# A change to a kernel

A Trainium2 kernel in raw Bass. Each change is traced through the code before it is run; then its result is given, and at the end why.

## The inputs

From the reference program:

~~~python
kernel_name = 'mk_recurrent_d1_jaxref_r8_ce7b84'
~~~

The reference program's inputs, by name, type and shape:

~~~text
L0_attn_x: float32 [8, 512, 128]
L0_attn_A: float32 [64, 64]
L0_attn_dt_A: float32 []
L0_attn_B_w: float32 [64, 128]
L0_attn_B_b: float32 [64]
L0_attn_C_w: float32 [64, 128]
L0_attn_C_b: float32 [64]
L0_attn_D_w: float32 [128, 64]
L0_attn_D_b: float32 [128]
L0_attn_conv_w: float32 [128, 1, 3]
L0_attn_conv_b: float32 [128]
L0_attn_gate_w: float32 [256, 128]
L0_attn_gate_b: float32 [256]
L0_attn_ln_in_g: float32 [128]
L0_attn_ln_in_b: float32 [128]
L0_attn_ln_st_g: float32 [64]
L0_attn_ln_st_b: float32 [64]
L0_ffn_ln_gamma: float32 [128]
L0_ffn_ln_beta: float32 [128]
L0_ffn_abel_w: float32 [128, 128]
L0_ffn_abel_b: float32 [128]
L0_ffn_moe_gate_w: float32 [128, 8]
L0_ffn_moe_gate_b: float32 [8]
L0_ffn_ew1: float32 [8, 128, 256]
L0_ffn_eb1: float32 [8, 256]
L0_ffn_ew2: float32 [8, 256, 128]
L0_ffn_eb2: float32 [8, 128]
L0_ffn_gens: float32 [3, 128, 128]
L0_ffn_gc_w: float32 [256, 1]
L0_ffn_gc_b: float32 [1]
~~~

## The kernel

This version passes the check below. Parts that the changes do not touch are left out, as marked.

~~~python
from contextlib import ExitStack
import concourse.bass as bass
from concourse import mybir
ALU = mybir.AluOpType
ACT = mybir.ActivationFunctionType
AX_X = mybir.AxisListType.X
F32 = mybir.dt.float32
BF16 = mybir.dt.bfloat16
F32R = mybir.dt.float32r
P = 128
EPS = 1e-5
SCALE_STEPS = 5
TAYLOR = 10
UNROLL = 8
SEG = 16
ROUNDS = 6
TOLERANCE = 3e-5
ds = bass.ds
RSQRT_MAGIC = float(0x5F3759DF)
RSQRT_FACTOR = -27.0 / 1024.0
def build(nc, I, out):
    NB, T, H = I["L0_attn_x"].shape
    S = I["L0_attn_A"].shape[0]
    E, _, F = I["L0_ffn_ew1"].shape
    NROT = I["L0_ffn_gens"].shape[0]
    K = F // P
    SUB = T // P
    NS = NB * SUB
    L = T // SEG
    assert NB * SEG == P and L % UNROLL == 0 and S == 64
    assert H == P and T % P == 0 and F % P == 0 and NROT + 1 == 4 and SUB == 4 and E == 8
    with ExitStack() as ctx:
        sems = {}
        def sem(name):
            if name not in sems:
                sems[name] = ctx.enter_context(nc.semaphore(name))
            return sems[name]
        def sb(name, shape, dt=F32):
            return ctx.enter_context(nc.sbuf_tensor(name, shape, dt))
        banks = [ctx.enter_context(nc.psum_tensor(f"bank{i}", [P, 512], F32)) for i in range(8)]
# ... lines 41 to 102 left out
        X = sb("X", [P, NS, P])
# ... lines 104 to 111 left out
        late = sb("late", [P, 2 * L * S])
        Wst = late[:, 0:L * S].rearrange("p (k n) -> p k n", n=S)
        CT = late[:, L * S:2 * L * S].rearrange("p (k n) -> p k n", n=P)
        Rho = sb("Rho", [P, L + 1])
        hT = sb("hT", [P, 2, K, T])
        pulled = sb("pulled", [P, SUB, P])
# ... lines 118 to 121 left out
        XE, XT, EX, ET = (ex[:, i * 512:(i + 1) * 512].rearrange("p (m n) -> p m n", m=4) for i in range(4))
# ... lines 123 to 126 left out
        def buf(i):
            return fx[:, i * 512:(i + 1) * 512].rearrange("p (s h) -> p s h", s=SUB)
# ... lines 129 to 133 left out
        N_W = 19
# ... lines 135 to 144 left out
        def per_expert(ap):
            return ap.unsqueeze(2).broadcast_to([P, NS, E])
        def split_product(pe, o, a, b, start=True, stop=True):
            pe.matmul(o, a[0], b[0], start=start, stop=False)
            pe.matmul(o, a[0], b[1], start=False, stop=False)
            return pe.matmul(o, a[1], b[0], start=False, stop=stop)
        def conv_tile(n):
            return xaT[:, n, :].rearrange("p (k n) -> p k n", k=SUB)
        with nc.Block() as front:
            @front.sync
            def _(sp):
                def load(dst, src, name="weights_loaded"):
                    sp.dma_start(dst, src).then_inc(sem(name), 16)
                def as_col(name):
                    return I[name].rearrange("(p a) -> p a", a=1)
                load(gens, I["L0_ffn_gens"].rearrange("m p n -> p m n"), "expm_loaded")
                load(A_in, I["L0_attn_A"], "expm_loaded")
                load(dt_row, I["L0_attn_dt_A"], "expm_loaded")
                load(gate_w[:, :, :], I["L0_attn_gate_w"].rearrange("(j p) h -> p j h", p=P), "matrices_loaded")
                load(BC_w[:, 0, :], I["L0_attn_B_w"], "matrices_loaded")
                load(BC_w[:, 1, :], I["L0_attn_C_w"], "matrices_loaded")
                load(D_w[:, 0, :], I["L0_attn_D_w"], "matrices_loaded")
                load(D_w[:, 1, :], I["L0_attn_D_w"], "matrices_loaded")
                load(ew2[:, :, :, :], I["L0_ffn_ew2"].rearrange("e (k p) d -> p e k d", p=P), "ew2_loaded")
                load(col["ln_in_g"], as_col("L0_attn_ln_in_g"))
                load(col["ln_in_b"], as_col("L0_attn_ln_in_b"))
                load(col["conv_b"], as_col("L0_attn_conv_b"))
                load(conv_w, I["L0_attn_conv_w"].rearrange("h a k -> h (a k)"))
                load(col["gate_b_in"], I["L0_attn_gate_b"][P:2 * P].rearrange("(p a) -> p a", a=1))
                load(col["ln_gamma"], as_col("L0_ffn_ln_gamma"))
                load(col["ln_beta"], as_col("L0_ffn_ln_beta"))
                load(col["B_b"][0:S], as_col("L0_attn_B_b"))
                for half in (slice(0, S), slice(S, P)):
                    load(col["ln_st_g"][half], as_col("L0_attn_ln_st_g"))
                    load(col["ln_st_b"][half], as_col("L0_attn_ln_st_b"))
                    load(C_b_col[half], as_col("L0_attn_C_b"))
                load(eb2[:, :], I["L0_ffn_eb2"])
                load(eb1_rows[:, :], I["L0_ffn_eb1"].rearrange("e (k p) -> (e k) p", p=P))
                load(gc_w_row, I["L0_ffn_gc_w"].rearrange("p a -> a p"))
                load(mgb_row, I["L0_ffn_moe_gate_b"].rearrange("(a p) -> a p", a=1))
                load(gc_b_row, I["L0_ffn_gc_b"].rearrange("(a p) -> a p", a=1))
                for i in range(3):
                    load(bias_in[i:i + 1, 0, :], I["L0_ffn_abel_b"].rearrange("(a p) -> a p", a=1), "biases_loaded")
                    load(bias_in[i:i + 1, 1, :], I["L0_attn_D_b"].rearrange("(a p) -> a p", a=1), "biases_loaded")
                    load(bias_in[i:i + 1, 2, :], I["L0_attn_gate_b"][0:P].rearrange("(a p) -> a p", a=1), "biases_loaded")
                load(abel_in[:, :], I["L0_ffn_abel_w"], "small_loaded")
                load(router_w[:, :], I["L0_ffn_moe_gate_w"], "small_loaded")
                load(ew1_in[:, :, :], I["L0_ffn_ew1"].rearrange("e d f -> d e f"), "ew1_loaded")
# ... lines 193 to 212 left out
                def split(high, low, value):
                    pool.tensor_copy(high, value).then_inc(sem("split_high"), 1)
                    parts.append(high)
                    pool.wait_ge(sem("split_high"), len(parts))
                    pool.tensor_tensor(low, value, high.bitcast(F32), ALU.subtract).then_inc(sem("split"), 1)
                def split_tile(n):
                    pool.wait_ge(sem("zT_used"), n + 1)
                    split(xf[:, 0, n, :], xf[:, 1, n, :], gi[:, n, :])
# ... lines 221 to 224 left out
                def bias_step(ins):
                    bias_steps.append(ins)
                    ins.then_inc(sem("bias_parts"), 1)
                    pool.wait_ge(sem("bias_parts"), len(bias_steps))
                def own(i, shape):
                    return ident[0:3, i:i + 1].unsqueeze(2).broadcast_to([3] + shape)
# ... lines 231 to 261 left out
            def _(pe):
                def z_transposes(n):
                    pe.wait_ge(sem("z_ready"), n + 1)
                    if n >= 2:
                        pe.wait_ge(sem("zT_used"), n - 1)
                    for s in range(SUB):
                        t = pe.transpose(banks[7 * (n % 2)][:, s * P:(s + 1) * P], zbuf[:, n % 2, s, :], ident[:, :])
                    t.then_inc(sem("zT"), 1)
                def ew2_transposes(q):
                    if q == 0:
                        pe.wait_ge(sem("ew2_loaded"), 16)
                    for i in range(4):
                        t = pe.transpose(banks[3 + q][:, i * P:(i + 1) * P], ew2[:, 2 * q + i // K, i % K, :], ident[:, :])
                    t.then_inc(sem("ew2_T"), 1)
                def gate_in(i):
                    pe.wait_ge(sem("conv"), i + 1)
                    if i < 2:
                        pe.wait_ge(sem("ew2T_copied"), i + 1)
                    else:
                        pe.wait_ge(sem("gate_read"), i - 1)
                    pe.matmul(banks[3 + i % 2][:, :], gate_wT[:, 1, :], xaT[:, conv_order[i], :], start=True, stop=True).then_inc(sem("gate_in"), 1)
                def tokens_product(bank, src, w, i, name):
                    g = group_order[i]
                    for k in range(8):
                        x = src[:, 2 * g + k // 4, (k % 4) * P:(k % 4 + 1) * P]
                        t = pe.matmul(banks[bank][:, k * S:(k + 1) * S], x, w, start=True, stop=True)
                    t.then_inc(sem(name), 1)
                def B_product(i):
                    pe.wait_ge(sem("gated"), min(2 * i + 3, NB))
                    if i >= 2:
                        pe.wait_ge(sem("B_copied"), i - 1)
                    elif i == 0:
                        pe.wait_ge(sem("ew2T_copied"), 3)
                        pe.wait_ge(sem("B_centred"), 1)
                    tokens_product(5 * (1 - i % 2), gi, B_wT[:, :], i, "B_proj")
                def ew2_rotation(q):
                    if q >= 2:
                        pe.wait_ge(sem("ew2r_ready"), q - 1)
                    for i in range(4 * q, 4 * q + 4):
                        t = pe.matmul(banks[1 + q % 2][:, (i % 4) * P:(i % 4 + 1) * P], ew2T[:, i // K, i % K, :], Rall[:, :], start=True, stop=True)
                    t.then_inc(sem("ew2_rotated"), 1)
                def router(n):
                    if n == 0:
                        pe.wait_ge(sem("small_loaded"), 32)
                        pe.wait_ge(sem("ew2T_copied"), 4)
                    pe.wait_ge(sem("zT_used"), n + 1)
                    for q in range(n * SUB, (n + 1) * SUB):
                        x = gi[:, n, (q % SUB) * P:(q % SUB + 1) * P]
                        t = pe.matmul(banks[6][:, q * E:(q + 1) * E], x, router_w[:, :], start=True, stop=True)
                    t.then_inc(sem("router"), 1)
# ... lines 312 to 346 left out
                for k in range(SCALE_STEPS):
# ... lines 348 to 359 left out
                    elif k == 3:
                        z_transposes(7)
                    else:
                        gate_in(0)
                    if k == 1:
# ... lines 365 to 399 left out
                for n in range(NB):
                    if n < 2:
                        pe.wait_ge(sem("gate_read"), NB)
                    else:
                        pe.wait_ge(sem("wdT_copied"), n - 1)
                    for s in range(SUB):
# ... lines 406 to 408 left out
            def _(act):
                xr = I["L0_attn_x"].rearrange("b (q k) h -> (b q) k h", k=L)
                for i in range(4):
                    part = slice(i * NS // 4, (i + 1) * NS // 4)
                    act.dma_start(X[:, part, :], xr[:, part, :]).then_inc(sem("x_loaded"), 16)
                def ew2_copy(q):
                    act.wait_ge(sem("ew2_T"), q + 1)
                    act.copy(ew2T[:, 2 * q:2 * q + 2, :, :], banks[3 + q][:, :].rearrange("p (e k f) -> p e k f", e=2, k=K)).then_inc(sem("ew2T_copied"), 1)
                def affine(n):
                    act.wait_ge(sem("zT"), n + 1)
                    z = banks[7 * (n % 2)][:, :]
                    act.activation(xpad[:, n * SUB + 1:(n + 1) * SUB + 1, :], z.rearrange("p (k n) -> p k n", k=SUB), ACT.Identity,
                                   bias=col["ln_in_b"], scale=col["ln_in_g"]).then_inc(sem("affine"), 1)
                    act.activation(gi[:, n, :], z, ACT.Identity, bias=col["ln_beta"], scale=col["ln_gamma"]).then_inc(sem("zT_used"), 1)
                def conv_centre(i):
                    n = conv_order[i]
                    act.wait_ge(sem("affine"), n + 1)
                    act.activation(conv_tile(n), xpad[:, n * SUB + 1:(n + 1) * SUB + 1, :], ACT.Identity, bias=col["conv_b"], scale=conv_w1)\
                       .then_inc(sem("conv_centre"), 1)
                def gate(i):
                    act.wait_ge(sem("router"), conv_order[i] + 1)
                    act.wait_ge(sem("split"), conv_order[i] + 2)
                    act.wait_ge(sem("gate_in"), i + 1)
                    act.activation(gi[:, conv_order[i], :], banks[3 + i % 2][:, :], ACT.Tanh, scale=0.5, bias=half_gate_b).then_inc(sem("gate_read"), 1)
                def rotated_copy(q):
                    act.wait_ge(sem("ew2_rotated"), q + 1)
                    act.copy(ew2[:, 2 * q:2 * q + 2, :, :], banks[1 + q % 2][:, :].rearrange("p (e k f) -> p e k f", e=2, k=K))\
                       .then_inc(sem("ew2r_ready"), 1)
# ... lines 437 to 460 left out
                for k in range(SCALE_STEPS + 1):
                    if k == 0:
                        act.wait_ge(sem("exp_T"), 1)
                    else:
                        act.wait_ge(sem("square_T"), k)
                    act.copy(ET[:, :, :], banks[2][:, :].rearrange("p (m n) -> p m n", m=4)).then_inc(sem("squared_T"), 1)
# ... lines 467 to 503 left out
            def _(dve):
                steps = {"norm_step": 0, "matrix_step": 0, "routing_step": 0}
                def step(ins, name):
                    steps[name] += 1
                    ins.then_inc(sem(name), 1)
                    dve.wait_ge(sem(name), steps[name])
                def stats(n):
                    if n % 2 == 0:
                        dve.wait_ge(sem("x_loaded"), 64)
                    for s in range(SUB):
                        t = dve.bn_stats(st[:, n * SUB + s, :], X[:, n * SUB + s, :])
                    t.then_inc(sem("stats"), 1)
                def z_tile(n):
                    if n >= 2:
                        dve.wait_ge(sem("zT"), n - 1)
                    for s in range(SUB):
                        q = n * SUB + s
                        t = dve.tensor_scalar(zbuf[:, n % 2, s, :], X[:, q, :], rz[:, q:q + 1], nmz[:, q:q + 1], ALU.mult, ALU.add)
                    t.then_inc(sem("z_ready"), 1)
                def conv(*tiles):
                    for i in tiles:
# ... lines 525 to 528 left out
                        elif n == 0:
                            dve.wait_ge(sem("edges"), 4)
                        else:
                            dve.wait_ge(sem("affine"), n + 2)
                        o = conv_tile(n)
# ... lines 534 to 541 left out
                def gated(i):
                    n = conv_order[i]
                    dve.wait_ge(sem("gate_read"), i + 1)
                    dve.scalar_tensor_tensor(out=gi[:, n, :], in0=gi[:, n, :], scalar=1.0, in1=xaT[:, n, :], op0=ALU.add, op1=ALU.mult).then_inc(sem("gated"), 1)
                def B_copy(i):
                    g = group_order[i]
                    dve.wait_ge(sem("B_proj"), i + 1)
                    dve.tensor_tensor(Dv[:, g * 8:g * 8 + 8, :], banks[5 * (1 - i % 2)][:, :].rearrange("p (k n) -> p k n", n=S),
                                      bias_all[:, 2, :].unsqueeze(1).broadcast_to([P, 8, S]), ALU.add).then_inc(sem("B_copied"), 1)
                def norm_statistics(part):
                    if part == 0:
                        dve.wait_ge(sem("stats"), NB)
                        dve.tensor_tensor(mean, st[:, :, 1], st[:, :, 4], ALU.add)
# ... lines 555 to 559 left out
                        dve.scalar_tensor_tensor(out=var, in0=tmp2, scalar=0.25, in1=var, op0=ALU.mult, op1=ALU.add).then_inc(sem("var_ready"), 1)
                    elif part == 1:
                        dve.wait_ge(sem("std_ready"), 1)
                        step(dve.reciprocal(r1, tmp), "norm_step")
                        step(dve.tensor_tensor(tmp2, r1, r1, ALU.mult), "norm_step")
                        dve.tensor_tensor(tmp2, tmp2, var, ALU.mult).then_inc(sem("var_ready"), 1)
                        dve.scalar_tensor_tensor(out=nm1, in0=mean, scalar=-1.0, in1=r1, op0=ALU.mult, op1=ALU.mult)
                    else:
                        dve.wait_ge(sem("std_ready"), 2)
                        step(dve.reciprocal(rz, tmp), "norm_step")
# ... lines 570 to 591 left out
                for k in range(TAYLOR - 1, 0, -1):
# ... lines 593 to 597 left out
                    elif k == 2:
                        z_tile(0)
                    else:
                        z_tile(1)
                    dve.wait_ge(sem("taylor_product"), TAYLOR - k)
# ... lines 603 to 608 left out
                for k in range(SCALE_STEPS):
# ... lines 610 to 613 left out
                    elif k == 3:
                        z_tile(7)
                    else:
                        conv(0)
                    dve.wait_ge(sem("square_T"), k + 1)
# ... lines 619 to 637 left out
                dve.wait_ge(sem("scan_bias"), 1)
                dve.tensor_copy(Mrep[:, :, :], banks[7][:, 2 * S:4 * S].rearrange("p (c n) -> p c n", c=2))
                dve.tensor_copy(bias_all[:, 0:2, :], banks[7][:, 0:2 * S].rearrange("p (c n) -> p c n", c=2)).then_inc(sem("bias_copied"), 1)
                gated(1)
                conv(5)
                dve.wait_ge(sem("bias_copied"), 1)
                dve.tensor_tensor(bias_all[:, 2, :], bias_all[:, 0, :], bias_all[:, 1, :], ALU.add).then_inc(sem("bias_sum"), 1)
                gated(2)
                conv(6, 7)
                for i in range(3, NB):
                    gated(i)
                dve.wait_ge(sem("bias_sum"), 1)
                dve.tensor_scalar(bias_all[:, 1, :], bias_all[:, 1, :], first_col[:, :], None, ALU.mult).then_inc(sem("first_bias"), 1)
                def largest(logits, m, r, onehot):
                    step(dve.tensor_reduce(m, logits, AX_X, ALU.max), "routing_step")
                    step(dve.tensor_tensor(onehot, logits, per_expert(m), ALU.is_equal), "routing_step")
                    step(dve.tensor_tensor(onehot, onehot, rank[:, :, :], ALU.mult), "routing_step")
                    step(dve.tensor_reduce(r, onehot, AX_X, ALU.max), "routing_step")
                    step(dve.tensor_tensor(onehot, rank[:, :, :], per_expert(r), ALU.is_equal), "routing_step")
                dve.wait_ge(sem("router"), NB)
                dve.wait_ge(sem("rank_ready"), 1)
                step(dve.tensor_tensor(lg, banks[6][:, 0:NS * E].rearrange("p (s e) -> p s e", s=NS),
                                       mgb_all.unsqueeze(1).broadcast_to([P, NS, E]), ALU.add), "routing_step")
                B_copy(0)
                largest(lg, m1, r_1, oh1)
                B_copy(1)
                step(dve.scalar_tensor_tensor(out=wd[:, :, :], in0=oh1, scalar=-3e38, in1=lg, op0=ALU.mult, op1=ALU.add), "routing_step")
                largest(wd[:, :, :], m2, r_2, oh2[:, :, :])
                dve.tensor_tensor(w1, m1, m2, ALU.subtract).then_inc(sem("margin"), 1)
                B_copy(2)
                B_copy(3)
                dve.wait_ge(sem("margin_tanh"), 1)
                dve.tensor_scalar(w1, tw, 0.5, 0.5, ALU.mult, ALU.add)
                step(dve.tensor_scalar(w2, tw, -0.5, 0.5, ALU.mult, ALU.add), "routing_step")
                dve.tensor_tensor(oh1, oh1, per_expert(w1), ALU.mult)
                step(dve.tensor_tensor(oh2[:, :, :], oh2[:, :, :], per_expert(w2), ALU.mult), "routing_step")
                dve.tensor_tensor(wd[:, :, :], oh1, oh2[:, :, :], ALU.add).then_inc(sem("weights"), 1)
                dve.wait_ge(sem("B_copied"), 4)
                dve.wait_ge(sem("first_bias"), 1)
                dve.tensor_tensor(Dv[:, 0, :], Dv[:, 0, :], bias_all[:, 1, :], ALU.subtract)
        FFN_ROUNDS = 4
        TILE_STEPS = FFN_ROUNDS * L // NB
        TPR = NB // FFN_ROUNDS
        assert (ROUNDS - FFN_ROUNDS) * L // UNROLL == NB
        assert TILE_STEPS % UNROLL == 0 and TILE_STEPS == 2 * E
        ring = sb("ring", [P, UNROLL, S])
        rs = sb("rs", [P, UNROLL])
        wT = sb("wT", [P, S])
        qv = sb("qv", [P, 6])
        q_now, y_steps, z_steps = qv[:, 0:1], [qv[:, 1:2], qv[:, 2:3]], [qv[:, 3:4], qv[:, 4:5], qv[:, 5:6]]
        sqj = sb("sqj", [P, S])
        d_now = sb("d_now", [P, 2, S])
        ends = sb("ends", [P, 2, S])
        start_now = sb("start_now", [P, S])
        start_old = sb("start_old", [P, S])
        drift = sb("drift", [P, 1])
        drift1 = sb("drift1", [1, 1])
        agreed = sb("agreed", [1, 1], mybir.dt.int32)
        HALF = UNROLL // 2
        PER = L + 1
        psY, psS, psF = banks[0][:, 0:S], banks[0][:, S:3 * S], banks[0][0:1, 3 * S:3 * S + P]
        last = ring[:, UNROLL - 1, :]
        def rsqrt(dve, y_out, count, during=lambda i: None):
            q = q_now
            y0, y1 = y_steps
            z0, z1, z2 = z_steps
            I32 = mybir.dt.int32
            def step(ins, i):
                ins.then_inc(sem(f"root_{i}"), 1)
                during(i)
                dve.wait_ge(sem(f"root_{i}"), count)
            step(dve.tensor_scalar(y0.bitcast(I32), q.bitcast(I32), -0.5, RSQRT_MAGIC, ALU.mult, ALU.add), 1)
            step(dve.scalar_tensor_tensor(out=z0, in0=y0, scalar=y0, in1=q, op0=ALU.mult, op1=ALU.mult), 2)
            step(dve.scalar_tensor_tensor(out=z1, in0=z0, scalar=-10.0 / 3.0, in1=z0, op0=ALU.add, op1=ALU.mult), 3)
            step(dve.scalar_tensor_tensor(out=y1, in0=z1, scalar=5.0, in1=y0, op0=ALU.add, op1=ALU.mult), 4)
            step(dve.scalar_tensor_tensor(out=z2, in0=y1, scalar=y1, in1=q, op0=ALU.mult, op1=ALU.mult), 5)
            step(dve.scalar_tensor_tensor(out=y_out, in0=z2, scalar=-64.0 / 3.0, in1=y1, op0=ALU.add, op1=ALU.mult), 6)
        def vector_steps(dve, r, k0, count, store, between=None):
            for i in range(count):
                k = k0 + i
                u = i % UNROLL
                turn = r * PER + k + 1
                prev = ring[:, (u - 1) % UNROLL, :]
                dve.wait_ge(sem("state"), turn)
                dve.tensor_tensor_reduce(sqj[:, :], prev, prev, 1.0 / S, EPS, ALU.mult, ALU.add, q_now).then_inc(sem("norm"), 1)
                dve.transpose(wT[:, :], prev).then_inc(sem("state_T"), 1)
                if between:
                    between(i)
                dve.wait_ge(sem("norm"), turn)
                if store and u % HALF == 0:
                    dve.wait_ge(sem("stored"), (r - FFN_ROUNDS) * (2 * L // HALF) + (k0 // HALF) * 2 + 2 * (i // HALF) + 2)
                def during(j):
                    if j == 1:
                        dve.tensor_copy(d_now[:, u % 2, :], Dv[:, ds(k, 1), :].squeeze(1))
                rsqrt(dve, rs[:, u:u + 1], turn, during)
                dve.wait_ge(sem("product"), turn)
                dve.scalar_tensor_tensor(out=ring[:, u, :], in0=psY, scalar=rs[:, u:u + 1], in1=d_now[:, u % 2, :],
                                         op0=ALU.mult, op1=ALU.add).then_inc(sem("state"), 1)
        def vector_boundary(dve, r, store):
            dve.wait_ge(sem("state"), r * PER + L + 1)
            dve.tensor_tensor_reduce(sqj[:, :], last, last, 1.0 / S, EPS, ALU.mult, ALU.add, q_now).then_inc(sem("norm"), 1)
            dve.tensor_copy(ends[:, 0, :], last)
            dve.tensor_copy(start_old[:, :], start_now[:, :])
            dve.wait_ge(sem("norm"), r * PER + L + 1)
            rsqrt(dve, Rho[:, L:L + 1], r * PER + L + 1)
            dve.tensor_scalar(ends[:, 1, :], last, Rho[:, L:L + 1], None, ALU.mult).then_inc(sem("state_T"), 1)
            dve.wait_ge(sem("product"), r * PER + L + 1)
            if store:
                dve.wait_ge(sem("stored"), (r + 1 - FFN_ROUNDS) * (2 * L // HALF) + 4)
            dve.tensor_copy(start_now[:, :], psS[:, S:2 * S]).then_inc(sem("new_start"), 1)
            dve.tensor_copy(last, psS[:, 0:S]).then_inc(sem("state"), 1)
        def tensor_step(pe, n):
            pe.wait_ge(sem("state_T"), n + 1)
            pe.sem_inc(sem("tick"), 1)
            for c in range(2):
                for a in range(4):
                    q = slice(32 * a, 32 * a + 32)
                    t = pe.matmul(psY[q], wT[q, 32 * c:32 * c + 32], Mrep[q, c, :], start=(c == 0), stop=(c == 1))
            t.then_inc(sem("product"), 1)
        def tensor_boundary(pe, r):
            pe.wait_ge(sem("state_T"), r * PER + L + 1)
            pe.matmul(psS, shift[:, :], ends[:, :, :].rearrange("p a s -> p (a s)"), start=True, stop=True).then_inc(sem("product"), 1)
        def vector_round(dve, r):
            peeled = isinstance(r, int)
            if peeled:
                def between(i):
                    if 3 <= i <= 3 + SUB:
                        vector_mix(dve, NB, i - 3)
                vector_steps(dve, r, 0, UNROLL, True, between)
            with dve.Fori(1 if peeled else 0, L // UNROLL) as j:
                vector_steps(dve, r, j * UNROLL, UNROLL, True)
            vector_boundary(dve, r, True)
        def tensor_round(pe, r, with_C=False):
            with pe.Fori(0, L // UNROLL) as j:
                for u in range(UNROLL):
                    tensor_step(pe, r * PER + j * UNROLL + u)
                    if with_C and u == 0:
                        n = (r - FFN_ROUNDS) * (L // UNROLL) + j
                        pe.wait_ge(sem("CT_copied"), n + 1)
                        pe.matmul(bE[0][:, :], C_wT[:, :, :].rearrange("p a n -> p (a n)"), xaT[:, ds(n, 1), :].squeeze(1), start=True, stop=True)\
                          .then_inc(sem("C_proj"), 1)
            tensor_boundary(pe, r)
        def pool_round(pool, r):
            with pool.Fori(0, L // UNROLL) as j:
                for h in range(2):
                    at = j * UNROLL + h * HALF
                    part = slice(h * HALF, (h + 1) * HALF)
                    pool.wait_ge(sem("state"), r * PER + j * UNROLL + (h + 1) * HALF + 1)
                    pool.tensor_copy(Wst[:, ds(at, HALF), :], ring[:, part, :]).then_inc(sem("stored"), 1)
                    pool.tensor_copy(Rho[:, ds(at, HALF)], rs[:, part]).then_inc(sem("stored"), 1)
        def rounds(eng, one_round):
            extra = {"with_C": True} if one_round is tensor_round else {}
            one_round(eng, FFN_ROUNDS, **extra)
            with eng.Fori(FFN_ROUNDS + 1, ROUNDS) as r:
                one_round(eng, r, **extra)
            if one_round is vector_round:
                eng.wait_ge(sem("new_start"), ROUNDS)
                eng.tensor_tensor(sqj[:, :], start_now[:, :], start_old[:, :], ALU.subtract).then_inc(sem("drift"), 1)
                eng.wait_ge(sem("drift"), 1)
                eng.tensor_reduce(drift[:, 0:1], sqj[:, :], AX_X, ALU.max, apply_absolute_value=True).then_inc(sem("drift_col"), 1)
                eng.wait_ge(sem("drift_row"), 1)
                eng.tensor_reduce(drift1[:, 0:1], psF, AX_X, ALU.max).then_inc(sem("drift"), 1)
                eng.wait_ge(sem("drift"), 2)
                eng.tensor_scalar(agreed[:, :], drift1[:, 0:1], TOLERANCE / abs(RSQRT_FACTOR), None, ALU.is_le).then_inc(sem("agreed"), 1)
            if one_round is tensor_round:
                eng.wait_ge(sem("drift_col"), 1)
                eng.transpose(psF, drift[:, 0:1], ident[:, :]).then_inc(sem("drift_row"), 1)
            eng.wait_ge(sem("agreed"), 1)
            settled = eng.value_load(agreed[0:1, 0:1], min_val=0, max_val=1)
            with eng.If(settled < 1):
                with eng.Fori(ROUNDS, SEG) as r:
                    one_round(eng, r)
            eng.end_ifs()
        xa_cur = zbuf[:, 0]
        xf_cur = sb("xf_cur", [P, 2, SUB, P], F32R)
        wdT_cur = zbuf[0:E, 1]
        gc_w_sum = gate_w[:, 0]
        junk = scratch[:, 0:2 * P].rearrange("p (a h) -> p a h", a=2)
        factor = gi_all[:, :, :].rearrange("p b (s h) -> p (b s) h", s=SUB)
        bH = banks[1:5]
        bE = banks[5:7]
        bR = banks[7]
        bR4 = bR[:, :].rearrange("p (s h) -> p s h", s=SUB)
        def vector_dot(dve, x, w, o, s, name):
            dve.tensor_tensor_reduce(junk[:, s % 2, :], x[:, s, :], w, 1.0, 0.0, ALU.mult, ALU.add, o[:, s:s + 1]).then_inc(sem(name), 1)
        def vector_mix(dve, n, s):
            if s == 0:
                dve.wait_ge(sem("difference"), n + 1)
            if s in (2, 3):
                dve.wait_ge(sem("dot_moe"), n * SUB + s - 1)
            if s < SUB:
                vector_dot(dve, diff, gc_w_all[:, P:2 * P], dot_d, s, "dot_moe")
            else:
                dve.wait_ge(sem("dot_moe"), (n + 1) * SUB)
                dve.wait_ge(sem("dot_abel"), (n + 1) * SUB)
                dve.tensor_tensor(gc, dot_a, dot_d, ALU.add).then_inc(sem("mix_dot"), 1)
        def scalar_mix(act, n, part):
            if part == 0:
                act.wait_ge(sem("mix_dot"), n + 1)
                act.activation(gg, gc, ACT.Tanh, scale=0.5, bias=half_gc_b).then_inc(sem("mix_tanh"), 1)
                act.wait_ge(sem("mix_tanh"), n + 1)
                act.activation(gg, gg, ACT.Copy, scale=0.5, bias=0.5).then_inc(sem("mix_gate"), 1)
                act.wait_ge(sem("mix_gate"), n + 1)
                for s in range(SUB):
                    t = act.activation(pulled[:, s, :], diff[:, s, :], ACT.Copy, scale=gg[:, s:s + 1])
                t.then_inc(sem("pulled"), 1)
            else:
                act.wait_ge(sem("ffn"), n + 1)
                act.activation(silu_t, base, ACT.Tanh, scale=0.5).then_inc(sem("silu_tanh"), 1)
        def pool_mix(pool, n, part):
            if part == 0:
                pool.wait_ge(sem("pulled"), n + 1)
                pool.wait_ge(sem("base"), n + 1)
                pool.tensor_tensor(base, base, pulled[:, :, :], ALU.add).then_inc(sem("ffn"), 1)
            elif part == 1:
                pool.wait_ge(sem("silu_tanh"), n + 1)
                pool.tensor_tensor(silu_t, silu_t, base, ALU.mult).then_inc(sem("silu_product"), 1)
            elif part == 2:
                pool.wait_ge(sem("silu_product"), n + 1)
                pool.tensor_tensor(base, silu_t, base, ALU.add).then_inc(sem("silu"), 1)
            elif part == 3:
                pool.wait_ge(sem("silu"), n + 1)
                pool.wait_ge(sem("gate"), n + 1)
                pool.tensor_tensor(gate_t, gate_t, base, ALU.mult).then_inc(sem("gate_product"), 1)
            else:
                pool.wait_ge(sem("gate_product"), n + 1)
                pool.tensor_tensor(factor[:, ds(n * SUB, SUB), :], gate_t, base, ALU.add).then_inc(sem("mixed"), 1)
        with nc.Block() as block:
            @block.sync
            def _(sp):
                for n in range(NB):
                    if n:
                        sp.wait_ge(sem("expert_bias"), 2 * n)
                        sp.wait_ge(sem("gate_pre"), n)
                    sp.dma_start(wdT_cur, wdT_all[:, n * SUB:(n + 1) * SUB, :]).then_inc(sem("wdT_cur"), 16)
                    sp.dma_start(xa_cur.rearrange("p s h -> p (s h)"), xaT[:, n, :]).then_inc(sem("xa_cur"), 16)
            @block.tensor
            def _(pe):
                with pe.Fori(0, FFN_ROUNDS) as r:
                    with pe.Fori(0, TPR) as t_:
                        n = r * TPR + t_
                        x_tile = [xf[:, a, ds(n, 1), :].squeeze(1) for a in range(2)]
                        def layer1(e):
                            pe.wait_ge(sem("hidden"), n * E + e + 1)
                            for k in range(K):
                                t = split_product(pe, bH[(e % 2) * 2 + k][:, :], [w[:, e, k * P:(k + 1) * P] for w in ew1], x_tile)
                            t.then_inc(sem("pre_hidden"), 1)
                        def layer2(e):
                            pe.wait_ge(sem("hidden"), n * E + e + 3)
                            pe.wait_ge(sem("scaled"), n * E + e + 1)
                            for s in range(SUB):
                                for k in range(K):
                                    t = pe.matmul(bE[e % 2][:, s * P:(s + 1) * P], hT[:, e % 2, k, s * P:(s + 1) * P], ew2[:, e, k, :],
                                                  start=(k == 0), stop=(k == K - 1))
                            t.then_inc(sem("expert_out"), 1)
                        def row_product(x, w, bias, name):
                            pe.matmul(bR[:, :], ones3[:, :], bias, start=True, stop=False)
                            for s in range(SUB):
                                t = pe.matmul(bR[:, s * P:(s + 1) * P], x[:, s, :], w, start=False, stop=(s == SUB - 1))
                            t.then_inc(sem(name), 1)
                        def experts_bias(subtiles):
                            if subtiles[0] == 0:
                                pe.wait_ge(sem("wdT_cur"), 16 * (n + 1))
                                pe.wait_ge(sem("gate"), n + 1)
                            for s in subtiles:
                                t = pe.matmul(bR[:, s * P:(s + 1) * P], wdT_cur[:, s, :], eb2r[:, :], start=True, stop=True)
                            t.then_inc(sem("expert_bias"), 1)
                        def abel_pre(subtiles):
                            if subtiles[0] == 0:
                                pe.wait_ge(sem("xf_cur"), n + 1)
                                pe.wait_ge(sem("sum_started"), n + 1)
                                pe.matmul(bR[:, :], ones3[:, :], abel_b3, start=True, stop=False)
                            for s in subtiles:
                                t = split_product(pe, bR[:, s * P:(s + 1) * P], [xf_cur[:, a, s, :] for a in range(2)], abel_w, False, s == SUB - 1)
                            t.then_inc(sem("abel_pre"), 1)
                        def gate_pre():
                            pe.wait_ge(sem("xa_cur"), 16 * (n + 1))
                            pe.wait_ge(sem("abel"), n + 1)
                            row_product(xa_cur, gate_wT[:, 0, :], gate_b3, "gate_pre")
                        layer1(0)
                        for i in range(TILE_STEPS):
                            tensor_step(pe, r * PER + t_ * TILE_STEPS + i)
                            if i % 2:
                                if i < TILE_STEPS - 1:
                                    layer2(i // 2)
                            elif i < TILE_STEPS - 2:
                                layer1(i // 2 + 1)
                            else:
                                layer2(E - 1)
                            if i in (0, 2):
                                experts_bias((i, i + 1))
                            if i in (6, 8):
                                abel_pre((i - 6, i - 5))
                            if i == TILE_STEPS - 1:
                                gate_pre()
                    tensor_boundary(pe, r)
                rounds(pe, tensor_round)
            @block.scalar
            def _(act):
                act.sem_inc(sem("hidden"), 2)
                act.sem_inc(sem("scaled"), 2)
                act.sem_inc(sem("gate"), 1)
                act.activation(junk_col[:, :], eps_col[:, :], ACT.Gelu)
                with act.Fori(0, NB) as n:
                    def gelus(e):
                        act.wait_ge(sem("pre_hidden"), n * E + e + 1)
                        if e >= 2:
                            act.wait_ge(sem("expert_out"), n * E + e - 1)
                        else:
                            act.wait_ge(sem("expert_out_seen"), n * E + e + 1)
                        for k in range(K):
                            t = act.activation(hT[:, e % 2, k, :], bH[(e % 2) * 2 + k][:, :], ACT.Gelu, bias=eb1_col[:, e, k:k + 1])
                        t.then_inc(sem("hidden"), 1)
                    def scale(e):
                        act.wait_ge(sem("expert_out"), n * E + e + 1)
                        act.wait_ge(sem("added"), n * E + e + 1)
                        for s in range(SUB):
                            w = wd[:, ds(n * SUB + s, 1), e:e + 1].squeeze(1)
                            t = act.activation(scaled[e % 2][:, s, :], bE[e % 2][:, s * P:(s + 1) * P], ACT.Copy, scale=w)
                        t.then_inc(sem("scaled"), 1)
                        act.sem_inc(sem("expert_out_seen"), 1)
                    gelus(0)
                    for a in range(2):
                        t = act.copy(xf_cur[:, a].rearrange("p s h -> p (s h)"), xf[:, a, ds(n, 1), :].squeeze(1))
                    t.then_inc(sem("xf_cur"), 1)
                    gelus(1)
                    scale(0)
                    act.wait_ge(sem("expert_bias"), 2 * (n + 1))
                    act.wait_ge(sem("difference"), n + 1)
                    act.copy(acc, bR4).then_inc(sem("sum_started"), 1)
                    gelus(2)
                    scale(1)
                    gelus(3)
                    scale(2)
                    gelus(4)
                    scalar_mix(act, n, 0)
                    act.wait_ge(sem("abel_pre"), 2 * (n + 1))
                    act.wait_ge(sem("dot_abel"), (n + 1) * SUB)
                    act.wait_ge(sem("base"), n + 1)
                    act.activation(abel, bR4, ACT.Gelu).then_inc(sem("abel"), 1)
                    scale(3)
                    gelus(5)
                    scale(4)
                    scalar_mix(act, n, 1)
                    gelus(6)
                    scale(5)
                    gelus(7)
                    scale(6)
                    act.wait_ge(sem("mixed"), n + 1)
                    for s in range(SUB):
                        q = n * SUB + s
                        t = act.activation(base[:, s, :], X[:, ds(q, 1), :].squeeze(1), ACT.Identity, scale=r1[:, ds(q, 1)], bias=nm1[:, ds(q, 1)])
                    t.then_inc(sem("residual"), 1)
                    act.wait_ge(sem("gate_pre"), n + 1)
                    act.activation(gate_t, bR4, ACT.Tanh, scale=0.5).then_inc(sem("gate"), 1)
                    scale(7)
                act.wait_ge(sem("scaled"), NB * E + 2)
                act.sem_inc(sem("CT_copied"), 1)
                scalar_mix(act, NB, 0)
                scalar_mix(act, NB, 1)
                with act.Fori(0, NB) as n:
                    act.wait_ge(sem("C_proj"), n + 1)
                    for a in range(2):
                        half = slice(a * S, (a + 1) * S)
                        t = act.activation(CT[half, ds(n * 2, 2), :], bE[0][half, :].rearrange("p (m a h) -> p m a h", m=2, a=2)[:, :, a, :],
                                           ACT.Identity, bias=C_b_col[half])
                    t.then_inc(sem("CT_copied"), 1)
                act.wait_ge(sem("agreed"), 1)
            @block.vector
            def _(dve):
                dve.memset(start_now[:, :], 0.0)
                dve.sem_inc(sem("dot_abel"), SUB)
                dve.tensor_tensor(gc_w_sum, gc_w_all[:, 0:P], gc_w_all[:, P:2 * P], ALU.add).then_inc(sem("gc_sum"), 1)
                dve.wait_ge(sem("gc_sum"), 1)
                dve.memset(last, 0.0).then_inc(sem("state"), 1)
                with dve.Fori(0, FFN_ROUNDS) as r:
                    with dve.Fori(0, TPR) as t_:
                        n = r * TPR + t_
                        def between(i):
                            if 3 <= i <= 3 + SUB:
                                vector_mix(dve, n, i - 3)
                            if 10 <= i < 10 + SUB:
                                dve.wait_ge(sem("abel"), n + 1)
                                vector_dot(dve, abel, gc_w_sum, dot_a, i - 10, "dot_abel")
                        vector_steps(dve, r, t_ * TILE_STEPS, TILE_STEPS, False, between)
                    vector_boundary(dve, r, False)
                rounds(dve, vector_round)
            @block.gpsimd
            def _(pool):
                pool.sem_inc(sem("stored"), 4)
                pool.sem_inc(sem("added"), 2)
                pool.sem_inc(sem("expert_out_seen"), 2)
                pool.sem_inc(sem("difference"), 1)
                pool.sem_inc(sem("base"), 1)
                with pool.Fori(0, NB) as n:
                    def add(e):
                        pool.wait_ge(sem("scaled"), n * E + e + 3)
                        if e == 0:
                            pool.wait_ge(sem("sum_started"), n + 1)
                        else:
                            pool.wait_ge(sem("added"), n * E + e + 2)
                        pool.tensor_tensor(acc, acc, scaled[e % 2], ALU.add).then_inc(sem("added"), 1)
                    add(0)
                    add(1)
                    add(2)
                    pool_mix(pool, n, 0)
                    add(3)
                    add(4)
                    pool_mix(pool, n, 1)
                    pool_mix(pool, n, 2)
                    add(5)
                    pool_mix(pool, n, 3)
                    pool_mix(pool, n, 4)
                    add(6)
                    add(7)
                    pool.wait_ge(sem("added"), n * E + E + 2)
                    pool.wait_ge(sem("abel"), n + 1)
                    pool.wait_ge(sem("pulled"), n + 1)
                    pool.wait_ge(sem("mix_dot"), n + 1)
                    pool.tensor_tensor(diff, acc, abel, ALU.subtract).then_inc(sem("difference"), 1)
                    pool.wait_ge(sem("residual"), n + 1)
                    pool.tensor_tensor(base, base, abel, ALU.add).then_inc(sem("base"), 1)
                for part in range(5):
                    pool_mix(pool, NB, part)
                rounds(pool, pool_round)
        csT = xaT[:, 0:4, :].rearrange("p a b -> p (a b)").rearrange("p (k n) -> p k n", n=P)
        outb = gi.rearrange("p b (s h) -> p b s h", s=SUB)
        with nc.Block() as block:
            @block.vector
            def _(dve):
                H2 = L // 4
                for g in range(4):
                    part = slice(g * H2, (g + 1) * H2)
                    r = Rho[:, g * H2 + 1:(g + 1) * H2 + 1]
                    dve.tensor_tensor(Wst[:, part, :], Wst[:, part, :], r.unsqueeze(2).broadcast_to([P, H2, S]), ALU.mult).then_inc(sem("normalised"), 1)
                for g in range(4):
                    part = slice(g * 4, (g + 1) * 4)
                    dve.wait_ge(sem("state_affine"), g + 1)
                    dve.tensor_tensor(csT[:, part, :], csT[:, part, :], CT[:, part, :], ALU.mult).then_inc(sem("csT"), 1)
                for n in range(NB):
                    dve.wait_ge(sem("ssm"), n + 1)
                    dve.scalar_tensor_tensor(out=outb[:, n], in0=banks[4 + n % 4][:, :].rearrange("p (s h) -> p s h", s=SUB), scalar=0.25,
                                             in1=factor[:, (n + 1) * SUB:(n + 2) * SUB, :], op0=ALU.mult, op1=ALU.mult).then_inc(sem("gated_ssm"), 1)
                    if n % 2:
                        dve.wait_ge(sem("gated_ssm"), n + 1)
                        dve.tensor_tensor(outb[:, n], outb[:, n], X[:, n * SUB:(n + 1) * SUB, :], ALU.add).then_inc(sem("odd_rows"), 1)
            @block.gpsimd
            def _(pool):
                for n in range(0, NB, 2):
                    pool.wait_ge(sem("gated_ssm"), n + 1)
                    pool.tensor_tensor(outb[:, n], outb[:, n], X[:, n * SUB:(n + 1) * SUB, :], ALU.add).then_inc(sem("even_rows"), 1)
            @block.tensor
            def _(pe):
                for g in range(4):
                    pe.wait_ge(sem("normalised"), g + 1)
                    for q in range(4 * g, 4 * g + 4):
                        t = pe.transpose(banks[g][:, (q % 4) * P:(q % 4 + 1) * P], Wst[:, 2 * q:2 * q + 2, :].rearrange("p k n -> p (k n)"), ident[:, :])
                    t.then_inc(sem("cs_T"), 1)
                for n in range(NB):
                    pe.wait_ge(sem("csT"), n // 2 + 1)
                    if n >= 4:
                        pe.wait_ge(sem("gated_ssm"), n - 3)
                    pe.matmul(banks[4 + n % 4][:, :], ones3[:, :], D_b3, start=True, stop=False)
                    for s in range(SUB):
                        t = pe.matmul(banks[4 + n % 4][:, s * P:(s + 1) * P], csT[:, 2 * n + s // 2, :], D_wT[:, s % 2, :],
                                      start=False, stop=(s == SUB - 1))
                    t.then_inc(sem("ssm"), 1)
            @block.scalar
            def _(act):
                for g in range(4):
                    act.wait_ge(sem("cs_T"), g + 1)
                    act.activation(csT[:, g * 4:g * 4 + 4, :], banks[g][:, :].rearrange("p (k n) -> p k n", k=4), ACT.Identity,
                                   scale=state_gain, bias=col["ln_st_b"]).then_inc(sem("state_affine"), 1)
            @block.sync
            def _(sp):
                rows_out = out.rearrange("b (q k) h -> (b q) k h", k=L)
                for n in range(NB):
                    sp.wait_ge(sem("odd_rows" if n % 2 else "even_rows"), n // 2 + 1)
                    sp.dma_start(rows_out[:, n * SUB:(n + 1) * SUB, :], outb[:, n]).then_inc(sem("out_stored"), 16)
                sp.wait_ge(sem("out_stored"), 16 * NB)
_INS = ["L0_attn_x", "L0_attn_A", "L0_attn_dt_A", "L0_attn_B_w", "L0_attn_B_b", "L0_attn_C_w", "L0_attn_C_b", "L0_attn_D_w",
        "L0_attn_D_b", "L0_attn_conv_w", "L0_attn_conv_b", "L0_attn_gate_w", "L0_attn_gate_b", "L0_attn_ln_in_g",
        "L0_attn_ln_in_b", "L0_attn_ln_st_g", "L0_attn_ln_st_b", "L0_ffn_ln_gamma", "L0_ffn_ln_beta", "L0_ffn_abel_w",
        "L0_ffn_abel_b", "L0_ffn_moe_gate_w", "L0_ffn_moe_gate_b", "L0_ffn_ew1", "L0_ffn_eb1", "L0_ffn_ew2", "L0_ffn_eb2",
        "L0_ffn_gens", "L0_ffn_gc_w", "L0_ffn_gc_b"]
def kernel(**inputs):
    import numpy as _np
    import concourse.bacc as _bacc
    from concourse import mybir as _mybir
    from concourse.bass_utils import run_bass_kernel_spmd as _run
    nc = _bacc.Bacc("TRN2", target_bir_lowering=False, num_devices=1)
    arrays, I = {}, {}
    for name in _INS:
        a = _np.ascontiguousarray(inputs[name])
        if a.ndim == 0 or name == "L0_attn_dt_A":
            a = a.reshape(1, 1)
        arrays[f"in_{name}"] = a
        I[name] = nc.dram_tensor(f"in_{name}", a.shape, _mybir.dt.from_np(a.dtype), kind="ExternalInput").ap()
    out = nc.dram_tensor("out_0", inputs["L0_attn_x"].shape, _mybir.dt.float32, kind="ExternalOutput").ap()
    build(nc, I, out)
    r = _run(nc, [arrays], core_ids=[0])
    return r.results[0]["out_0"]
~~~

## The check

Each version is built for the chip and then run in the instruction-level simulator with its race detector on. The run must end, and the outputs must be finite and agree with the reference within bounds. A version can fail by a data race, a semaphore race, a deadlock, NaN or inf, wrong values, a read of memory that it has not written, or a refusal by the build. The simulator fills memory that was never written with NaN and refuses most reads of bytes that still belong to an earlier tile.

## Change 1, to the kernel above

~~~diff
--- before.py
+++ after.py
@@ -777,14 +777,22 @@
                         pe.matmul(bE[0][:, :], C_wT[:, :, :].rearrange("p a n -> p (a n)"), xaT[:, ds(n, 1), :].squeeze(1), start=True, stop=True)\
                           .then_inc(sem("C_proj"), 1)
             tensor_boundary(pe, r)
+        def store_states(pool, r, j, h):
+            at = j * UNROLL + h * HALF
+            part = slice(h * HALF, (h + 1) * HALF)
+            pool.wait_ge(sem("state"), r * PER + j * UNROLL + (h + 1) * HALF + 1)
+            pool.tensor_copy(Wst[:, ds(at, HALF), :], ring[:, part, :]).then_inc(sem("stored"), 1)
+            pool.tensor_copy(Rho[:, ds(at, HALF)], rs[:, part]).then_inc(sem("stored"), 1)
         def pool_round(pool, r):
-            with pool.Fori(0, L // UNROLL) as j:
-                for h in range(2):
-                    at = j * UNROLL + h * HALF
-                    part = slice(h * HALF, (h + 1) * HALF)
-                    pool.wait_ge(sem("state"), r * PER + j * UNROLL + (h + 1) * HALF + 1)
-                    pool.tensor_copy(Wst[:, ds(at, HALF), :], ring[:, part, :]).then_inc(sem("stored"), 1)
-                    pool.tensor_copy(Rho[:, ds(at, HALF)], rs[:, part]).then_inc(sem("stored"), 1)
+            if isinstance(r, int):
+                for i in range(2 * L // UNROLL):
+                    store_states(pool, r, i // 2, i % 2)
+                    if 2 <= i < 7:
+                        pool_mix(pool, NB, i - 2)
+            else:
+                with pool.Fori(0, L // UNROLL) as j:
+                    for h in range(2):
+                        store_states(pool, r, j, h)
         def rounds(eng, one_round):
             extra = {"with_C": True} if one_round is tensor_round else {}
             one_round(eng, FFN_ROUNDS, **extra)
@@ -851,6 +859,7 @@
                 pool.tensor_tensor(base, base, pulled[:, :, :], ALU.add).then_inc(sem("ffn"), 1)
             elif part == 1:
                 pool.wait_ge(sem("silu_tanh"), n + 1)
+                pool.wait_ge(sem("ffn"), n + 2 if isinstance(n, int) else n + 1)
                 pool.tensor_tensor(silu_t, silu_t, base, ALU.mult).then_inc(sem("silu_product"), 1)
             elif part == 2:
                 pool.wait_ge(sem("silu_product"), n + 1)
@@ -993,15 +1002,18 @@
                     scale(7)
                 act.wait_ge(sem("scaled"), NB * E + 2)
                 act.sem_inc(sem("CT_copied"), 1)
-                scalar_mix(act, NB, 0)
-                scalar_mix(act, NB, 1)
-                with act.Fori(0, NB) as n:
+                def C_copy(n):
                     act.wait_ge(sem("C_proj"), n + 1)
                     for a in range(2):
                         half = slice(a * S, (a + 1) * S)
                         t = act.activation(CT[half, ds(n * 2, 2), :], bE[0][half, :].rearrange("p (m a h) -> p m a h", m=2, a=2)[:, :, a, :],
                                            ACT.Identity, bias=C_b_col[half])
                     t.then_inc(sem("CT_copied"), 1)
+                scalar_mix(act, NB, 0)
+                C_copy(0)
+                scalar_mix(act, NB, 1)
+                with act.Fori(1, NB) as n:
+                    C_copy(n)
                 act.wait_ge(sem("agreed"), 1)
             @block.vector
             def _(dve):
@@ -1057,8 +1069,6 @@
                     pool.tensor_tensor(diff, acc, abel, ALU.subtract).then_inc(sem("difference"), 1)
                     pool.wait_ge(sem("residual"), n + 1)
                     pool.tensor_tensor(base, base, abel, ALU.add).then_inc(sem("base"), 1)
-                for part in range(5):
-                    pool_mix(pool, NB, part)
                 rounds(pool, pool_round)
         csT = xaT[:, 0:4, :].rearrange("p a b -> p (a b)").rearrange("p (k n) -> p k n", n=P)
         outb = gi.rearrange("p b (s h) -> p b s h", s=SUB)
~~~

### Trace

1. Hunks in order.
 - `store_states(pool, r, j, h)`: the body of the old pool loop becomes a helper. It touches `ring`, `rs`, `Wst`, `Rho`, and the semaphores `state` and `stored`.
 - `pool_round`: for an int `r` it is unrolled, with `pool_mix(pool, NB, i - 2)` after stores 2 to 6; otherwise the old `Fori` remains.
 - `pool_mix` part 1: a new wait on `ffn`, for `n + 2` when `n` is an int, else for `n + 1`.
 - Scalar queue: `C_copy(n)` becomes a helper. `C_copy(0)` now sits between `scalar_mix(act, NB, 0)` and `scalar_mix(act, NB, 1)`, and the loop runs from 1.
 - Pool queue: the five `pool_mix(pool, NB, part)` calls before `rounds` are removed.

2. Constants. `assert NB * SEG == P` with SEG = 16 and P = 128 gives NB = 8. `SUB = T // P` must be 4, so T = 512 and L = 512 // 16 = 32. Then PER = 33, HALF = 4 and L // UNROLL = 4. The unrolled loop has 2 * 32 // 8 = 8 trips, i = 0..7.

3. `store_states`, index by index. For i = 0: j = 0, h = 0, at = 0, part 0:4, and the wait is `state` >= 4*33 + 0 + 4 + 1 = 137. For i = 5: j = 2, h = 1, at = 20, part 4:8, wait 132 + 16 + 8 + 1 = 157. For i = 7: at = 28, wait 132 + 24 + 9 = 165. The old loop gives the same numbers with j as a loop register. Is `ds(at, HALF)` with a plain int in range? at runs 0..28 with 4 columns, inside L = 32 for `Wst` and 33 for `Rho`. This closes.

4. Which path does each round take? `one_round(eng, FFN_ROUNDS, **extra)` passes the int 4, so the unrolled branch runs once. The two `Fori` calls of `rounds` pass loop values, which `vector_round` already separates by `isinstance(r, int)`. The five mix parts therefore run exactly once: i = 2 gives part 0, i = 3 part 1, up to i = 6 giving part 4. The count of mixes is unchanged.

5. Part 0 at i = 2. It waits `pulled` >= 9 and `base` >= 9. `base` starts with `pool.sem_inc(sem("base"), 1)` and gains 8 in the loop, reaching 9. `pulled` gains one per `scalar_mix(act, n, 0)`; the ninth comes from `scalar_mix(act, NB, 0)`, which waits `mix_dot` >= 9. That comes from `vector_mix(dve, NB, 4)` at i = 7 of the vector's peeled first 8 steps. Can the vector get there without pool? Its `stored` waits at k0 = 0 are 2 and 4, and `pool.sem_inc(sem("stored"), 4)` covers both. Part 0 can therefore run, and it raises `ffn`.

6. Part 1 at i = 3. The lines are `pool.wait_ge(sem("silu_tanh"), n + 1)` and then `pool.wait_ge(sem("ffn"), n + 2 if isinstance(n, int) else n + 1)`. Here n is NB, taken from a shape and used in `range(NB)`, so it is an int, and the wait is for 10. What does `ffn` reach? Its only printed increment is `.then_inc(sem("ffn"), 1)` in part 0.
 - In `pool.Fori(0, NB)`, trip n = 0 takes it to 1.
 - Trip n = 3 takes it to 4.
 - Trip n = 7 takes it to 8.
 - The call at i = 2 takes it to 9.
 No later call exists: the register-valued rounds contain no `pool_mix`, and the old calls are removed.

7. Might `ffn` have a starting credit, as `base` and `difference` do? The block's `sem_inc` lines name `stored`, `added`, `expert_out_seen`, `difference`, `base` on pool, `hidden`, `scaled`, `gate`, `CT_copied`, `expert_out_seen` on scalar, `dot_abel` on vector and `tick` on tensor. `ffn` is not among them. The reader agrees: `act.wait_ge(sem("ffn"), n + 1)` in `scalar_mix` part 1 must follow the part 0 of the same n, which makes `ffn` exactly n + 1 after it. A credit would let that read of `base` pass early. The maximum is 9, and the wait for 10 cannot be met.

8. In the FFN loop, n is a `Fori` value, so the wait is `n + 1`: trip 0 waits 1 with `ffn` at 1, trip 7 waits 8 with `ffn` at 8. Those waits are met, so the kernel passes this loop and reaches the peeled round.

9. What follows the blocked wait? Pool has done stores 0 to 3, so `stored` = 4 + 8 = 12. The vector's waits for round 4 are `(k0 // HALF) * 2 + 2 * (i // HALF) + 2`: at k = 16 it needs 10, at k = 20 it needs 12, at k = 24 it needs 14. It halts at k = 24. Tensor gets `state_T` for that step, issued before the `stored` wait, and then waits for the next. `agreed` is produced by the vector after the rounds, so the other engines do not finish either. Nothing downstream can raise `ffn`; the stall is permanent.

10. `C_copy(0)` on scalar. It waits `C_proj` >= 1; tensor issues that product at j = 0, u = 0 after `CT_copied` >= 1, which `act.sem_inc(sem("CT_copied"), 1)` gives after `scaled` has reached 66. No cycle arises with `scalar_mix` part 0 ahead of it, since `mix_dot` 9 comes at i = 7 of the vector's first 8 steps, and tensor asks for `CT_copied` >= 2, which `C_copy(0)` gives, only at j = 1. `CT[half, ds(0, 2), :]` is in range, and the loop from 1 yields `C_proj` waits 2 to 8 as before. Scalar then reaches part 1 with `ffn` >= 9 satisfied and raises `silu_tanh` to 9, so pool's first wait in part 1 is passed and the second is the blocking one.

11. Stores 0 to 2 now precede mix part 0. The placement of `base`, `silu_t` and `gate_t` is in left-out lines, so an overlap with `Wst` cannot be tested and is not assumed. On the printed lines `late` is an allocation of its own. `factor` for the last tile is still written by part 4 in the same block, ahead of the final block that reads it, had the run got there.

12. Weighing. The store indices, the moved C copy and part 0 close on printed counts. The decisive line is the added `ffn` wait: 10 is asked on every schedule and 9 is all that is ever posted. Pool should stop in the peeled round, vector at k = 24, and the rest behind them. The forecast is a hang, before any output is stored.

Verdict before the run: it deadlocks (chance of passing: 2 in 100).

### Result

The version deadlocked.

~~~text
DeadlockException: Deadlock detected!
simulate(): machine quiescent with 12 timeline(s) still parked — deadlock:
  Core 0: PL waits for an instruction of its own.
  The program has branches, so an instruction said to be still to come may never run.
  Core 0: PL is stuck at I-4222 (TensorTensor, kernel.py:863): ffn (Sem209) is 9 and must be >= 10. PL I-4258 (TensorTensor, kernel.py:859) would add 1, but comes 22 instructions after this wait, on the same engine.
  Core 0: ACT is stuck at I-4594 (FusedRegOps, just before kernel.py:1009): C_proj (Sem196) is 4 and must be >= 5. PE I-1498 (Matmult, kernel.py:777) adds 1 on each pass of its loop, and PE is stuck in that loop at I-1502; 1 more instruction would add to it.
  Core 0: PE is stuck at I-1502 (EventSemaphore, just before kernel.py:755): state_T (Sem185) is 157 
~~~

## Trying a fix

Step 6 found it: `ffn` is 9, I-4222 needs 10. Ask `n + 1`. The later I-4258, line 859, shows a second part 0: one-trip `Fori(FFN_ROUNDS + 1, ROUNDS)` likely passes an int. Mixes need a `FFN_ROUNDS` guard, or `base` gains `pulled` twice. The message is cut after `state_T`.

~~~diff
--- before.py
+++ after.py
@@ -788,5 +788,5 @@
                 for i in range(2 * L // UNROLL):
                     store_states(pool, r, i // 2, i % 2)
-                    if 2 <= i < 7:
+                    if r == FFN_ROUNDS and 2 <= i < 7:
                         pool_mix(pool, NB, i - 2)
             else:
@@ -860,5 +860,5 @@
             elif part == 1:
                 pool.wait_ge(sem("silu_tanh"), n + 1)
-                pool.wait_ge(sem("ffn"), n + 2 if isinstance(n, int) else n + 1)
+                pool.wait_ge(sem("ffn"), n + 1)
                 pool.tensor_tensor(silu_t, silu_t, base, ALU.mult).then_inc(sem("silu_product"), 1)
             elif part == 2:
~~~

Part 1 now asks for 9, which part 0 of the same tile posts, so stores 4 to 7 follow and the vector passes k = 24. The guard keeps the five mix parts to round 4, even if round 5 is also unrolled with an int. The remaining risk is left-out placement: `base`, `silu_t` or `gate_t` might overlap bytes of `late` that stores or `C_copy(0)` now write earlier. The counts otherwise close, so a pass is likely. Chance of passing: 87 in 100.

The patched version passed the check.

The run confirms that, with both hunks in, the stall is gone and the values agree; the patched version was not run on a chip. It cures the fault and gives up nothing of the change. No run tested the `r == FFN_ROUNDS` guard alone, so its need, and the int it guards against, stay likely. `vector_round` tests only `isinstance(r, int)`; if round 5 gets an int there too, the same guard on its `between` would keep `vector_mix(dve, NB, i - 3)` from repeating.

## Why change 1 failed

The rule is counting: beyond its starting value, a semaphore can meet a wait only through increments that come before the wait on its own queue, or that other engines or DMAs post without themselves depending on that wait. Before the change, `pool.wait_ge(sem("silu_tanh"), n + 1)` already protected part 1, because ACT raises `silu_tanh` only after its own wait for `ffn` at `n + 1`. A chip would hang too: the Trainium skill's page on debugging hangs lists unsatisfiable semaphore waits as a cause.

The trace in hindsight. The forecast was right, and by the real cause: step 6 counted the increments of `ffn`, and step 7 excluded a starting credit in that block. One claim does not stand: step 6 says "No later call exists", and step 4 that the mix parts run exactly once, but the message names a part 0 add behind the wait. The printed lines do not show why, though a one-trip `Fori(FFN_ROUNDS + 1, ROUNDS)` that hands over a plain int would explain it; step 4's sentence that both `Fori` calls pass loop values would then be false as well. The verdict is unchanged, because that add sits behind the blocked wait on the same engine. Step 9's `stored` count holds, and it agrees with `state_T` at 157: 4*33 + 24 = 156 increments before step 24, plus the one from that step's transpose, issued before the `stored` wait. Step 10's C path also fits the message. Step 11 left the placement of `base`, `silu_t` and `gate_t` open because those lines are left out; the patched version keeps the interleaving and passed, so the check found no harmful overlap there.

To carry over. When a change adds a wait with a count that depends on the caller, count every increment that can be posted before it, from the starting value through the last loop trip and the tail call, and compare the total at each call with the value asked for there.
